# A change to a kernel

A Trainium2 kernel in Tile. Each change is traced through the code before it is run; then its result is given, and at the end why.

## The kernel

This version passes the check below.

~~~python
from contextlib import ExitStack
import concourse.bass as bass
import concourse.tile as tile
from concourse import mybir
from concourse.bass import ts
from concourse.masks import make_identity
from concourse._compat import with_exitstack
from concourse.ap import dram_disjoint_views
F32 = mybir.dt.float32
I32 = mybir.dt.int32
AF = mybir.ActivationFunctionType
ALU = mybir.AluOpType
AX = mybir.AxisListType
@with_exitstack
def kernel_body(
    ctx: ExitStack,
    tc: tile.TileContext,
    x: bass.AP,
    w_qkv: bass.AP,
    b_qkv: bass.AP,
    w_out: bass.AP,
    b_out: bass.AP,
    W: bass.AP,
    router_w: bass.AP,
    w1: bass.AP,
    b1: bass.AP,
    w2: bass.AP,
    b2: bass.AP,
    out: bass.AP,
):
    nc = tc.nc
    P = 128
    B, C, S = x.shape
    E, D, FF = w1.shape
    INNER = w_out.shape[0]
    DK = 64
    SCALE = DK ** (-0.5)
    NCC = C // P
    NT = S // P
    NH2 = S // 512
    NPAIR = INNER // P
    NFC = FF // P
    GROUPS = [[0, 1, 2, 3], [4, 5, 6], [7]]
    WROW = NCC * FF + NFC * D + NFC + D
    NWB = 3
    dram = ctx.enter_context(tc.tile_pool(name="dram", bufs=1, space=bass.MemoryType.DRAM))
    const = ctx.enter_context(tc.tile_pool(name="const", bufs=1))
    one = ctx.enter_context(tc.tile_pool(name="one", bufs=1))
    two = ctx.enter_context(tc.tile_pool(name="two", bufs=2))
    four = ctx.enter_context(tc.tile_pool(name="four", bufs=4))
    small = ctx.enter_context(tc.tile_pool(name="small", bufs=6))
    rowp = ctx.enter_context(tc.tile_pool(name="rowp", bufs=6))
    keep = ctx.enter_context(tc.tile_pool(name="keep", bufs=6))
    ps_big = ctx.enter_context(tc.tile_pool(name="ps_big", bufs=3, space=bass.MemoryType.PSUM))
    ps_acc = ctx.enter_context(tc.tile_pool(name="ps_acc", bufs=2, space=bass.MemoryType.PSUM))
    def big(name):
        return ps_big.tile([P, 1024], F32, tag="big", name=name)
    def acc(name):
        return ps_acc.tile([P, 512], F32, tag="acc", name=name)
    def load_x(b):
        xT = two.tile([P, NCC, S], F32, tag="xT", name=f"xT_{b}")
        nc.sync.dma_start(xT, x[b].rearrange("(cc p) s -> p cc s", p=P))
        return xT
    wqkv = const.tile([P, NCC, 3, INNER], F32, name="wqkv")
    w_src = w_qkv.rearrange("(cc p) (h t d) -> p cc t h d", p=P, t=3, d=DK)
    for t in range(3):
        for cc in range(NCC):
            nc.sync.dma_start(
                wqkv[:, cc, t, :].rearrange("p (h d) -> p h d", d=DK), w_src[:, cc, t]
            )
    next_x = load_x(0)
    b_src = b_qkv.rearrange("(h t d) -> t h d", t=3, d=DK)
    b_rows = four.tile([NPAIR, 2, P], F32, tag="xb", name="b_rows")
    for t in range(2):
        nc.sync.dma_start(
            b_rows[:, t, :].rearrange("g (h d) -> g h d", d=DK),
            b_src[t].rearrange("(g h) d -> g h d", h=2),
        )
    b_v = const.tile([P, INNER], F32, name="b_v")
    nc.sync.dma_start(
        b_v.rearrange("p (h d) -> p h d", d=DK), b_src[2].partition_broadcast(P)
    )
    wo = const.tile([P, NPAIR, C], F32, name="wo")
    nc.sync.dma_start(wo, w_out.rearrange("(g p) c -> p g c", p=P))
    b_o = const.tile([P, C], F32, name="b_o")
    nc.sync.dma_start(b_o, b_out.partition_broadcast(P))
    W_rows = two.tile([P, NCC, D], F32, tag="tr", name="W_rows")
    nc.gpsimd.dma_start(W_rows, W.rearrange("(ec p) d -> p ec d", p=P))
    r_rows = four.tile([E, D], F32, tag="hb", name="r_rows")
    nc.gpsimd.dma_start(r_rows, router_w)
    b1_rows = four.tile([E * NFC, P], F32, tag="vs", name="b1_rows")
    nc.gpsimd.dma_start(b1_rows, b1.rearrange("e (fc p) -> (e fc) p", p=P))
    ident = const.tile([P, P], F32, name="ident")
    make_identity(nc, ident)
    rank = const.tile([P, NT, E], F32, name="rank")
    for e in range(E):
        nc.gpsimd.memset(rank[:, :, e : e + 1], float(E - e))
    e_iota = const.tile([P, E], F32, name="e_iota")
    nc.gpsimd.iota(
        e_iota, [[1, E]], base=0, channel_multiplier=0, allow_small_or_imprecise_dtypes=True
    )
    NBMAX = max(2 * len(g) * NT + E - 1 for g in GROUPS)
    b_iota = const.tile([P, NBMAX], F32, name="b_iota")
    nc.gpsimd.iota(
        b_iota, [[1, NBMAX]], base=0, channel_multiplier=0, allow_small_or_imprecise_dtypes=True
    )
    p_iota = const.tile([P, 1], F32, name="p_iota")
    nc.gpsimd.iota(
        p_iota, [[1, 1]], base=0, channel_multiplier=1, allow_small_or_imprecise_dtypes=True
    )
    ones = const.tile([P, P], F32, name="ones")
    nc.gpsimd.memset(ones, 1.0)
    before = const.tile([P, P], F32, name="before")
    nc.gpsimd.affine_select(
        before,
        ones,
        pattern=[[1, P]],
        base=0,
        channel_multiplier=-1,
        compare_op=ALU.is_gt,
        fill=0.0,
    )
    later = const.tile([P, E, NT], F32, name="later")
    nc.gpsimd.memset(later, 1.0)
    nc.gpsimd.memset(later[:, :, 0:1], 0.0)
    zero = const.tile([P, 2 * D], F32, name="zero")
    nc.gpsimd.memset(zero, 0.0)
    wpack = dram.tile([E * P, WROW], F32, name="wpack")
    wp = wpack.rearrange("(e p) c -> e p c", p=P)
    for dc in range(NCC):
        nc.gpsimd.dma_start(
            wp[:, :, ts(dc, FF)], w1.rearrange("e (dc p) f -> dc e p f", p=P)[dc]
        )
    for fc in range(NFC):
        at = NCC * FF
        nc.gpsimd.dma_start(
            wp[:, :, at + fc * D : at + (fc + 1) * D],
            w2.rearrange("e (fc p) d -> fc e p d", p=P)[fc],
        )
    at = NCC * FF + NFC * D + NFC
    for e in range(E):
        nc.gpsimd.dma_start(wp[e, :, at : at + D], b2[e].partition_broadcast(P))
    wbs = [const.tile([P, WROW], F32, name=f"wb_{i}") for i in range(NWB)]
    ps = acc("ps_bqk")
    for t in range(2):
        nc.tensor.transpose(ps[:, ts(t, NPAIR)], b_rows[:, t, :], ident[:NPAIR, :NPAIR])
    b_qk = const.tile([P, 2, NPAIR], F32, name="b_qk")
    nc.vector.tensor_copy(b_qk.rearrange("p t g -> p (t g)"), ps[:, : 2 * NPAIR])
    ps = acc("ps_W")
    for ec in range(NCC):
        for dc in range(NCC):
            nc.tensor.transpose(
                ps[:, dc * D + ec * P : dc * D + (ec + 1) * P], W_rows[:, ec, ts(dc, P)], ident
            )
    WT = const.tile([P, NCC, D], F32, name="WT")
    nc.vector.tensor_copy(WT.rearrange("p dc e -> p (dc e)"), ps)
    ps = acc("ps_r")
    for dc in range(NCC):
        nc.tensor.transpose(ps[:, ts(dc, E)], r_rows[:, ts(dc, P)], ident[:E, :E])
    rT = const.tile([P, NCC, E], F32, name="rT")
    nc.vector.tensor_copy(rT.rearrange("p dc e -> p (dc e)"), ps[:, : NCC * E])
    ps = acc("ps_b1")
    nc.tensor.transpose(ps[:, : E * NFC], b1_rows, ident[: E * NFC, : E * NFC])
    b1T = const.tile([P, E * NFC], F32, name="b1T")
    nc.vector.tensor_copy(b1T, ps[:, : E * NFC])
    at = NCC * FF + NFC * D
    nc.sync.dma_start(
        wpack.rearrange("(e p) c -> p e c", p=P)[:, :, at : at + NFC],
        b1T.rearrange("p (e fc) -> p e fc", fc=NFC),
    )
    def bcast(t, n):
        return t.unsqueeze(2).to_broadcast([P, NT, n])
    def layer_norm(t, dst, eps, name):
        mv = small.tile([P, NT, 2], F32, tag="mv", name=f"mv_{name}")
        for i in range(NT):
            st = small.tile([P, nc.vector.BN_STATS_DIM], F32, tag="st", name=f"st_{name}_{i}")
            nc.vector.bn_stats(st, t[:, i, :])
            nc.vector.bn_aggr(mv[:, i, :], st)
        rstd = small.tile([P, NT], F32, tag="rstd", name=f"rstd_{name}")
        nc.vector.tensor_scalar_add(rstd, mv[:, :, 1], eps)
        nc.scalar.activation(rstd, rstd, AF.Sqrt)
        nc.vector.reciprocal(rstd, rstd)
        for i in range(NT):
            nc.vector.tensor_scalar(
                dst[:, i, :], t[:, i, :], mv[:, i, 0:1], rstd[:, i : i + 1], ALU.subtract, ALU.mult
            )
    def to_channels(t, dst, name):
        for cc in range(NCC):
            pt = big(f"pt_{name}_{cc}")
            for i in range(NT):
                nc.tensor.transpose(pt[:, ts(i, P)], t[:, i, ts(cc, P)], ident)
            nc.vector.tensor_copy(dst[:, cc, :], pt)
    def project(b, xT, g, t):
        pq = big(f"pqk_{b}_{g}_{t}")
        for cc in range(NCC):
            for n in range(NH2):
                nc.tensor.matmul(
                    pq[:, ts(n, 512)],
                    wqkv[:, cc, t, ts(g, P)],
                    xT[:, cc, ts(n, 512)],
                    start=(cc == 0),
                    stop=(cc == NCC - 1),
                )
        dst = two.tile([P, S], F32, tag=f"qk{t}", name=f"qk{t}_{b}_{g}")
        nc.vector.tensor_scalar(
            dst, pq, b_qk[:, t, g : g + 1], SCALE if t == 0 else 1.0, ALU.add, ALU.mult
        )
        return dst
    def values(b, xT):
        v = one.tile([P, NT, INNER], F32, tag="v", name=f"v_{b}")
        for i in range(0, NT, 2):
            pv = big(f"pv_{b}_{i}")
            for j in range(2):
                for cc in range(NCC):
                    nc.tensor.matmul(
                        pv[:, ts(j, 512)],
                        xT[:, cc, ts(i + j, P)],
                        wqkv[:, cc, 2, :],
                        start=(cc == 0),
                        stop=(cc == NCC - 1),
                    )
            for j in range(2):
                nc.vector.tensor_add(v[:, i + j, :], pv[:, ts(j, 512)], b_v)
        return v
    def head_scores(b, g, j, q, k, v):
        sums = small.tile([P, 2], F32, tag="sums", name=f"sums_{b}_{g}_{j}")
        exps = []
        pss = []
        for h in range(2):
            pss.append(big(f"psc_{b}_{g}_{j}_{h}"))
        for n in range(NH2):
            for h in range(2):
                r = slice(h * DK, (h + 1) * DK)
                nc.tensor.matmul(
                    pss[h][:, ts(n, 512)], k[r, ts(j, P)], q[r, ts(n, 512)], start=True, stop=True
                )
        for h in range(2):
            nmax = small.tile([P, 1], F32, tag="nmax", name=f"nmax_{b}_{g}_{j}_{h}")
            nc.vector.tensor_reduce(nmax, pss[h], AX.X, ALU.max, negate=True)
            ex = four.tile([P, 1024], F32, tag="exps", name=f"ex_{b}_{g}_{j}_{h}")
            nc.scalar.activation(
                ex, pss[h], AF.Exp, bias=nmax, scale=1.0, accum_out=sums[:, h : h + 1]
            )
            exps.append(ex)
        rs = small.tile([P, 2], F32, tag="rs", name=f"rs_{b}_{g}_{j}")
        nc.vector.reciprocal(rs, sums)
        vs = four.tile([P, 2, DK], F32, tag="vs", name=f"vs_{b}_{g}_{j}")
        nc.vector.tensor_mul(
            vs,
            v[:, j, ts(g, P)].rearrange("p (h d) -> p h d", d=DK),
            rs.unsqueeze(2).to_broadcast([P, 2, DK]),
        )
        return exps, vs
    def head_values(j, exps, vs, po):
        for n in range(NH2):
            for h in range(2):
                nc.tensor.matmul(
                    po[n][h * DK : (h + 1) * DK, :],
                    vs[:, h, :],
                    exps[h][:, ts(n, 512)],
                    start=(j == 0),
                    stop=(j == NT - 1),
                )
    def layer0(b, xT):
        v = values(b, xT)
        res = one.tile([P, NPAIR, S], F32, tag="res", name=f"res_{b}")
        pending = None
        def finish(g, j, exps, vs, po):
            head_values(j, exps, vs, po)
            if j == NT - 1:
                for n in range(NH2):
                    nc.scalar.copy(res[:, g, ts(n, 512)], po[n])
        for g in range(NPAIR):
            q = project(b, xT, g, 0)
            k = project(b, xT, g, 1)
            po = None
            for j in range(NT):
                exps, vs = head_scores(b, g, j, q, k, v)
                if pending is not None:
                    finish(*pending)
                if po is None:
                    po = [acc(f"po_{b}_{g}_{n}") for n in range(NH2)]
                pending = (g, j, exps, vs, po)
        finish(*pending)
        t1 = two.tile([P, NT, C], F32, tag="t1", name=f"t1_{b}")
        for i in range(NT):
            pr = acc(f"pr_{b}_{i}")
            for g in range(NPAIR):
                nc.tensor.matmul(
                    pr[:, :C], res[:, g, ts(i, P)], wo[:, g, :], start=(g == 0), stop=False
                )
            for cc in range(NCC):
                nc.tensor.matmul(
                    pr[:, ts(cc, P)], xT[:, cc, ts(i, P)], ident, start=False, stop=(cc == NCC - 1)
                )
            nc.vector.tensor_add(t1[:, i, :], pr[:, :C], b_o)
        return t1
    def attend(b, t1):
        n1 = one.tile([P, NT, D], F32, tag="n", name=f"n1_{b}")
        layer_norm(t1, n1, 1e-5, f"a{b}")
        nT = one.tile([P, NCC, S], F32, tag="nT", name=f"nT_{b}")
        to_channels(n1, nT, f"n1_{b}")
        xa = one.tile([P, NCC, S], F32, tag="xa", name=f"xa_{b}")
        for ec in range(NCC):
            px = big(f"px_{b}_{ec}")
            for dc in range(NCC):
                for n in range(NH2):
                    nc.tensor.matmul(
                        px[:, ts(n, 512)],
                        WT[:, dc, ts(ec, P)],
                        nT[:, dc, ts(n, 512)],
                        start=(dc == 0),
                        stop=(dc == NCC - 1),
                    )
            nc.vector.tensor_copy(xa[:, ec, :], px)
        t2 = t1
        def scores(i):
            psc = big(f"ps1_{b}_{i}")
            for ec in range(NCC):
                for n in range(NH2):
                    nc.tensor.matmul(
                        psc[:, ts(n, 512)],
                        xa[:, ec, ts(i, P)],
                        nT[:, ec, ts(n, 512)],
                        start=(ec == 0),
                        stop=(ec == NCC - 1),
                    )
            nmax = small.tile([P, 1], F32, tag="nmax", name=f"nmax1_{b}_{i}")
            nc.vector.tensor_reduce(nmax, psc, AX.X, ALU.max, negate=True)
            ex = four.tile([P, 1024], F32, tag="exps", name=f"ex1_{b}_{i}")
            ssum = small.tile([P, 1], F32, tag="ssum", name=f"ssum_{b}_{i}")
            nc.scalar.activation(ex, psc, AF.Exp, bias=nmax, scale=1.0, accum_out=ssum)
            return ex, ssum
        def mix(i, ex, ssum):
            pt = big(f"pa_{b}_{i}")
            for m in range(NT):
                nc.tensor.transpose(pt[:, ts(m, P)], ex[:, ts(m, P)], ident)
            aT = two.tile([P, S], F32, tag="tr", name=f"aT_{b}_{i}")
            nc.vector.tensor_copy(aT, pt)
            py = acc(f"py_{b}_{i}")
            for m in range(NT):
                nc.tensor.matmul(
                    py[:, :D], aT[:, ts(m, P)], n1[:, m, :], start=(m == 0), stop=(m == NT - 1)
                )
            rs = small.tile([P, 1], F32, tag="rs1", name=f"rs1_{b}_{i}")
            nc.vector.reciprocal(rs, ssum)
            nc.vector.scalar_tensor_tensor(
                t2[:, i, :], py[:, :D], rs, t1[:, i, :], ALU.mult, ALU.add
            )
        pending = None
        for i in range(NT):
            now = (i, *scores(i))
            if pending is not None:
                mix(*pending)
            pending = now
        mix(*pending)
        return t2
    def gates(b, nT):
        pl = acc(f"pl_{b}")
        for i in range(NT):
            for dc in range(NCC):
                nc.tensor.matmul(
                    pl[:, ts(i, E)],
                    nT[:, dc, ts(i, P)],
                    rT[:, dc, :],
                    start=(dc == 0),
                    stop=(dc == NCC - 1),
                )
        def tmp(tag):
            return small.tile([P, NT, E], F32, tag=tag, name=f"{tag}_{b}", bufs=1)
        def col(tag):
            return small.tile([P, NT], F32, tag=tag, name=f"{tag}_{b}", bufs=1)
        pl3 = pl[:, : NT * E].rearrange("p (i e) -> p i e", e=E)
        m = col("g_m")
        nc.vector.tensor_reduce(m, pl3, AX.X, ALU.max)
        p = tmp("g_p")
        nc.vector.tensor_sub(p, pl3, bcast(m, E))
        nc.scalar.activation(p, p, AF.Exp)
        z = col("g_z")
        nc.vector.tensor_reduce(z, p, AX.X, ALU.add)
        nc.vector.reciprocal(z, z)
        nc.vector.tensor_mul(p, p, bcast(z, E))
        def first_of_max(src, tag):
            top, best = col(f"{tag}_top"), col(f"{tag}_best")
            hot = tmp(f"{tag}_hot")
            nc.vector.tensor_reduce(top, src, AX.X, ALU.max)
            nc.vector.tensor_tensor(hot, src, bcast(top, E), ALU.is_equal)
            nc.vector.tensor_mul(hot, hot, rank)
            nc.vector.tensor_reduce(best, hot, AX.X, ALU.max)
            nc.vector.tensor_tensor(hot, hot, bcast(best, E), ALU.is_equal)
            return top, hot
        top1, hot1 = first_of_max(p, "g_1")
        rest = tmp("g_rest")
        nc.vector.scalar_tensor_tensor(rest, hot1, -2.0, p, ALU.mult, ALU.add)
        top2, hot2 = first_of_max(rest, "g_2")
        total = col("g_total")
        nc.vector.tensor_add(total, top1, top2)
        nc.vector.tensor_scalar_max(total, total, 1e-12)
        nc.vector.reciprocal(total, total)
        gate = keep.tile([P, 2, NT], F32, tag="gate", name=f"gate_{b}")
        nc.vector.tensor_mul(gate[:, 0], top1, total)
        nc.vector.tensor_mul(gate[:, 1], top2, total)
        return gate, (hot1, hot2)
    class Group:
        def __init__(self, n, items):
            self.n, self.items = n, items
            self.cap = len(items) * S
            self.nb = 2 * len(items) * NT + E - 1
            self.rows = dram.tile([E * self.cap, D], F32, name=f"rows_{n}")
            self.views = dram_disjoint_views(self.rows, 2 * NT * len(items))
            self.y = dram.tile([self.nb * P, D], F32, name=f"y_{n}")
            self.sums = [dram.tile([P, NT, D], F32, name=f"sums_{b}") for b in items]
            self.counts = None
            self.kept = {}
            per = E * self.cap // (2 * P)
            for c in range(0, per, 32):
                nc.sync.dma_start(
                    self.rows.rearrange("(p c r) d -> p c (r d)", p=P, r=2)[:, c : c + 32],
                    zero.unsqueeze(1).to_broadcast([P, 32, 2 * D]),
                )
    def dispatch(b, t2, group):
        n2 = one.tile([P, NT, D], F32, tag="n", name=f"n2_{b}")
        layer_norm(t2, n2, 1e-5, f"f{b}")
        nT = one.tile([P, NCC, S], F32, tag="nT", name=f"n2T_{b}")
        to_channels(n2, nT, f"n2_{b}")
        gate, hots = gates(b, nT)
        def tmp(tag):
            return small.tile([P, NT, E], F32, tag=tag, name=f"{tag}_{b}", bufs=1)
        both = tmp("d_both")
        nc.vector.tensor_add(both, hots[0], hots[1])
        pc = acc(f"pc_{b}")
        flat = both.rearrange("p i e -> p (i e)")
        nc.tensor.matmul(pc[:, : NT * E], before, flat, start=True, stop=True)
        pn = acc(f"pn_{b}")
        nc.tensor.matmul(pn[:, : NT * E], ones, flat, start=True, stop=True)
        per = small.tile([P, E, NT], F32, tag="d_per", name=f"d_per_{b}", bufs=1)
        nc.vector.tensor_copy(per, pn[:, : NT * E].rearrange("p (i e) -> p e i", e=E))
        upto = small.tile([P, E, NT], F32, tag="d_upto", name=f"d_upto_{b}", bufs=1)
        nc.vector.tensor_tensor_scan(
            upto.rearrange("p e i -> p (e i)"),
            later.rearrange("p e i -> p (e i)"),
            per.rearrange("p e i -> p (e i)"),
            0.0,
            ALU.mult,
            ALU.add,
        )
        rows = tmp("d_rows")
        nc.vector.tensor_sub(rows.rearrange("p i e -> p e i"), upto, per)
        nc.vector.tensor_add(
            rows, rows, pc[:, : NT * E].rearrange("p (i e) -> p i e", e=E)
        )
        counts = keep.tile([P, E], F32, tag="counts", name=f"counts_{b}")
        if group.counts is None:
            nc.vector.tensor_copy(counts, upto[:, :, NT - 1])
        else:
            nc.vector.tensor_add(
                rows, rows, group.counts.unsqueeze(1).to_broadcast([P, NT, E])
            )
            nc.vector.tensor_add(counts, group.counts, upto[:, :, NT - 1])
        group.counts = counts
        kept = []
        for k in range(2):
            hot = hots[k]
            sel = tmp("d_sel")
            nc.vector.tensor_mul(sel, hot, rows)
            row = keep.tile([P, NT], F32, tag=f"row{k}", name=f"row{k}_{b}")
            nc.vector.tensor_reduce(row, sel, AX.X, ALU.add)
            nc.vector.tensor_mul(sel, hot, e_iota.unsqueeze(1).to_broadcast([P, NT, E]))
            exp = keep.tile([P, NT], F32, tag=f"exp{k}", name=f"exp{k}_{b}")
            nc.vector.tensor_reduce(exp, sel, AX.X, ALU.add)
            to = small.tile([P, NT], F32, tag="d_to", name=f"d_to_{b}_{k}", bufs=2)
            nc.vector.scalar_tensor_tensor(to, exp, float(group.cap), row, ALU.mult, ALU.add)
            at = small.tile([P, NT], I32, tag="d_at", name=f"d_at_{b}_{k}", bufs=2)
            nc.vector.tensor_copy(at, to)
            kept.append((row, exp, at))
        for i in range(NT):
            for k in range(2):
                at = kept[k][2]
                view = group.views[2 * (NT * group.items.index(b) + i) + k]
                nc.gpsimd.indirect_dma_start(
                    out=view[:, :],
                    out_offset=bass.IndirectOffsetOnAxis(ap=at[:, i : i + 1], axis=0),
                    in_=n2[:, i, :],
                    in_offset=None,
                )
        nc.gpsimd.tensor_add(t2, t2, n2)
        nc.sync.dma_start(group.sums[group.items.index(b)], t2)
        group.kept[b] = gate, [(row, exp) for row, exp, _ in kept]
    def plan(group):
        n, nb, cap = group.n, group.nb, group.cap
        counts = group.counts
        steps = cap // P
        def tmp(tag, shape, dtype=F32):
            return small.tile([P, *shape], dtype, tag=tag, name=f"{tag}_{n}", bufs=1)
        below = tmp("p_below", [E, steps])
        edge = tmp("p_edge", [steps])
        nc.vector.tensor_scalar_mul(edge, b_iota[:, :steps], float(P))
        nc.vector.tensor_tensor(
            below,
            counts.unsqueeze(2).to_broadcast([P, E, steps]),
            edge.unsqueeze(1).to_broadcast([P, E, steps]),
            ALU.is_gt,
        )
        blocks = tmp("p_blocks", [E])
        nc.vector.tensor_reduce(blocks, below, AX.X, ALU.add)
        ends = tmp("p_ends", [E])
        nc.vector.tensor_tensor_scan(ends, ones[:, :E], blocks, 0.0, ALU.mult, ALU.add)
        first = keep.tile([P, E], F32, tag="first", name=f"first_{n}", bufs=2)
        nc.vector.tensor_sub(first, ends, blocks)
        mine = tmp("p_mine", [nb, E])
        of = b_iota[:, :nb].unsqueeze(2).to_broadcast([P, nb, E])
        nc.vector.tensor_tensor(
            mine, of, ends.unsqueeze(1).to_broadcast([P, nb, E]), ALU.is_ge
        )
        e_of = tmp("p_e", [nb])
        nc.vector.tensor_reduce(e_of, mine, AX.X, ALU.add)
        nc.vector.tensor_scalar_min(e_of, e_of, float(E - 1))
        nc.vector.tensor_tensor(
            mine,
            e_of.unsqueeze(2).to_broadcast([P, nb, E]),
            e_iota.unsqueeze(1).to_broadcast([P, nb, E]),
            ALU.is_equal,
        )
        base = tmp("p_base", [E])
        nc.vector.tensor_scalar(base, first, -float(P), p_iota, ALU.mult, ALU.add)
        last = tmp("p_last", [E])
        nc.vector.tensor_scalar(last, counts, 1.0, -1.0, ALU.max, ALU.add)
        work = tmp("p_work", [nb, E])
        lo, hi = tmp("p_lo", [nb]), tmp("p_hi", [nb])
        for dst, src in ((lo, base), (hi, last)):
            nc.vector.tensor_mul(work, mine, src.unsqueeze(1).to_broadcast([P, nb, E]))
            nc.vector.tensor_reduce(dst, work, AX.X, ALU.add)
        nc.vector.scalar_tensor_tensor(lo, b_iota[:, :nb], float(P), lo, ALU.mult, ALU.add)
        nc.vector.tensor_tensor(lo, lo, hi, ALU.min)
        nc.vector.scalar_tensor_tensor(lo, e_of, float(cap), lo, ALU.mult, ALU.add)
        row_at = keep.tile([P, NBMAX], I32, tag="row_at", name=f"row_at_{n}", bufs=2)
        nc.vector.tensor_copy(row_at[:, :nb], lo)
        nc.vector.tensor_scalar(hi, e_of, float(P), p_iota, ALU.mult, ALU.add)
        same = tmp("p_same", [nb])
        nc.vector.tensor_tensor(
            same[:, NWB:], e_of[:, NWB:], e_of[:, : nb - NWB], ALU.is_equal
        )
        nc.vector.scalar_tensor_tensor(
            hi[:, NWB:], same[:, NWB:], float(E * P), hi[:, NWB:], ALU.mult, ALU.add
        )
        w_at = keep.tile([P, NBMAX], I32, tag="w_at", name=f"w_at_{n}", bufs=2)
        nc.vector.tensor_copy(w_at[:, :nb], hi)
        for b in group.items:
            gate, kept = group.kept[b]
            ats = []
            for k, (row, exp) in enumerate(kept):
                hot = small.tile([P, NT, E], F32, tag="d_sel", name=f"p_hot_{b}_{k}", bufs=1)
                nc.vector.tensor_tensor(
                    hot,
                    exp.unsqueeze(2).to_broadcast([P, NT, E]),
                    e_iota.unsqueeze(1).to_broadcast([P, NT, E]),
                    ALU.is_equal,
                )
                nc.vector.tensor_mul(
                    hot, hot, first.unsqueeze(1).to_broadcast([P, NT, E])
                )
                to = small.tile([P, NT], F32, tag="d_to", name=f"p_to_{b}_{k}", bufs=2)
                nc.vector.tensor_reduce(to, hot, AX.X, ALU.add)
                nc.vector.scalar_tensor_tensor(to, to, float(P), row, ALU.mult, ALU.add)
                at = keep.tile([P, NT], I32, tag=f"yat{k}", name=f"yat{k}_{b}")
                nc.vector.tensor_copy(at, to)
                ats.append(at)
            group.kept[b] = gate, ats
        return row_at, w_at
    def experts(group):
        n = group.n
        row_at, w_at = plan(group)
        def fetch(b):
            wb = wbs[b % NWB]
            nc.gpsimd.indirect_dma_start(
                out=wb[:, :],
                out_offset=None,
                in_=wpack[:, :],
                in_offset=bass.IndirectOffsetOnAxis(ap=w_at[:, b : b + 1], axis=0),
                bounds_check=E * P - 1,
                oob_is_err=False,
            )
            xr = rowp.tile([P, D], F32, tag="xr", name=f"xr_{n}_{b}")
            nc.gpsimd.indirect_dma_start(
                out=xr[:, :],
                out_offset=None,
                in_=group.rows[:, :],
                in_offset=bass.IndirectOffsetOnAxis(ap=row_at[:, b : b + 1], axis=0),
            )
            px = big(f"px_{n}_{b}")
            for dc in range(NCC):
                nc.tensor.transpose(px[:, ts(dc, P)], xr[:, ts(dc, P)], ident)
            xb = four.tile([P, NCC, P], F32, tag="xb", name=f"xb_{n}_{b}")
            nc.vector.tensor_copy(xb.rearrange("p c t -> p (c t)"), px[:, : NCC * P])
            return xb
        def hidden(b, xb):
            wb = wbs[b % NWB]
            ph = big(f"ph_{n}_{b}")
            for fc in range(NFC):
                for dc in range(NCC):
                    nc.tensor.matmul(
                        ph[:, ts(fc, P)],
                        wb[:, dc * FF + fc * P : dc * FF + (fc + 1) * P],
                        xb[:, dc, :],
                        start=(dc == 0),
                        stop=(dc == NCC - 1),
                    )
            hT = four.tile([P, NFC, P], F32, tag="hb", name=f"hb_{n}_{b}")
            at = NCC * FF + NFC * D
            for fc in range(NFC):
                nc.scalar.activation(
                    hT[:, fc, :],
                    ph[:, ts(fc, P)],
                    AF.Gelu,
                    bias=wb[:, at + fc : at + fc + 1],
                    scale=1.0,
                )
            return hT
        def collect(b, hT):
            wb = wbs[b % NWB]
            py = acc(f"pe_{n}_{b}")
            at = NCC * FF
            for fc in range(NFC):
                nc.tensor.matmul(
                    py[:, :D],
                    hT[:, fc, :],
                    wb[:, at + fc * D : at + (fc + 1) * D],
                    start=(fc == 0),
                    stop=(fc == NFC - 1),
                )
            at += NFC * D + NFC
            yb = four.tile([P, D], F32, tag="yb", name=f"yb_{n}_{b}")
            nc.vector.tensor_add(yb, py[:, :D], wb[:, at : at + D])
            nc.sync.dma_start(group.y[ts(b, P), :], yb)
        line = [None, None]
        for b in range(group.nb + 2):
            if line[1] is not None:
                collect(*line[1])
            line[1] = (line[0][0], hidden(*line[0])) if line[0] is not None else None
            line[0] = (b, fetch(b)) if b < group.nb else None
    def results(group):
        for b in group.items:
            gate, ats = group.kept[b]
            sums = group.sums[group.items.index(b)]
            total = one.tile([P, NT, D], F32, tag="n", name=f"o_{b}")
            nc.sync.dma_start(total, sums)
            for i in range(NT):
                for k in range(2):
                    yk = four.tile([P, D], F32, tag="yk", name=f"yk{k}_{b}_{i}")
                    nc.gpsimd.indirect_dma_start(
                        out=yk[:, :],
                        out_offset=None,
                        in_=group.y[:, :],
                        in_offset=bass.IndirectOffsetOnAxis(ap=ats[k][:, i : i + 1], axis=0),
                    )
                    nc.vector.scalar_tensor_tensor(
                        total[:, i, :],
                        yk,
                        gate[:, k, i : i + 1],
                        total[:, i, :],
                        ALU.mult,
                        ALU.add,
                    )
            for cc in range(NCC):
                pt = big(f"pout_{b}_{cc}")
                for i in range(NT):
                    nc.tensor.transpose(pt[:, ts(i, P)], total[:, i, ts(cc, P)], ident)
                oT = two.tile([P, S], F32, tag="tr", name=f"oT_{b}_{cc}")
                nc.vector.tensor_copy(oT, pt)
                nc.sync.dma_start(out[b, ts(cc, P), :], oT)
    groups = [Group(n, items) for n, items in enumerate(GROUPS)]
    waiting = []
    for b in range(B):
        group = next(g for g in groups if b in g.items)
        xT = next_x
        if b + 1 < B:
            next_x = load_x(b + 1)
        t1 = layer0(b, xT)
        t2 = attend(b, t1)
        dispatch(b, t2, group)
        for g in waiting:
            experts(g)
            results(g)
        waiting = [group] if b == group.items[-1] else []
    for g in waiting:
        experts(g)
        results(g)
_INS = [
    "x",
    "L0_conv_w_qkv",
    "L0_conv_b_qkv",
    "L0_conv_w_out",
    "L0_conv_b_out",
    "L1_attn_W",
    "L1_ffn_router_w",
    "L1_ffn_w1",
    "L1_ffn_b1",
    "L1_ffn_w2",
    "L1_ffn_b2",
]
def kernel(**inputs):
    import numpy as _np
    import concourse.bacc as _bacc
    from concourse.bass_utils import run_bass_kernel_spmd as _run
    nc = _bacc.Bacc("TRN2", target_bir_lowering=False, num_devices=1)
    shape = inputs["x"].shape
    flat = (shape[0], shape[1], shape[2] * shape[3])
    arrays, args = {}, []
    for name in _INS:
        a = _np.ascontiguousarray(inputs[name])
        if name == "x":
            a = a.reshape(flat)
        arrays[f"in_{name}_dram"] = a
        args.append(
            nc.dram_tensor(
                f"in_{name}_dram", a.shape, mybir.dt.from_np(a.dtype), kind="ExternalInput"
            ).ap()
        )
    args.append(nc.dram_tensor("out_0_dram", flat, F32, kind="ExternalOutput").ap())
    with tile.TileContext(nc) as tc:
        kernel_body(tc, *args)
    r = _run(nc, [arrays], core_ids=[0])
    return r.results[0]["out_0_dram"].reshape(shape)
~~~

## The check

Each version is built for the chip and then run in the instruction-level simulator with its race detector on. The run must end, and the outputs must be finite and agree with the reference within bounds. A version can fail by a data race, a semaphore race, a deadlock, NaN or inf, wrong values, a read of memory that it has not written, or a refusal by the build. The simulator fills memory that was never written with NaN and refuses most reads of bytes that still belong to an earlier tile. Tile gives a tile its slot at its first write; tiles of one tag take their slots in the order in which the code first writes them, while other ready work may be reordered; a deadlock over slots is found when the kernel is built.

## Change 1, to the kernel above

~~~diff
--- before.py
+++ after.py
@@ -40,7 +40,9 @@
     NH2 = S // 512
     NPAIR = INNER // P
     NFC = FF // P
-    GROUPS = [[0, 1, 2, 3], [4, 5, 6], [7]]
+    GROUPS = [list(range(B - 1)), [B - 1]]
+    R = 2
+    BR = R * P
     WROW = NCC * FF + NFC * D + NFC + D
     NWB = 3
     dram = ctx.enter_context(tc.tile_pool(name="dram", bufs=1, space=bass.MemoryType.DRAM))
@@ -49,7 +51,7 @@
     two = ctx.enter_context(tc.tile_pool(name="two", bufs=2))
     four = ctx.enter_context(tc.tile_pool(name="four", bufs=4))
     small = ctx.enter_context(tc.tile_pool(name="small", bufs=6))
-    rowp = ctx.enter_context(tc.tile_pool(name="rowp", bufs=6))
+    rowp = ctx.enter_context(tc.tile_pool(name="rowp", bufs=3))
     keep = ctx.enter_context(tc.tile_pool(name="keep", bufs=6))
     ps_big = ctx.enter_context(tc.tile_pool(name="ps_big", bufs=3, space=bass.MemoryType.PSUM))
     ps_acc = ctx.enter_context(tc.tile_pool(name="ps_acc", bufs=2, space=bass.MemoryType.PSUM))
@@ -70,7 +72,7 @@
             )
     next_x = load_x(0)
     b_src = b_qkv.rearrange("(h t d) -> t h d", t=3, d=DK)
-    b_rows = four.tile([NPAIR, 2, P], F32, tag="xb", name="b_rows")
+    b_rows = two.tile([NPAIR, 2, P], F32, tag="xb", name="b_rows")
     for t in range(2):
         nc.sync.dma_start(
             b_rows[:, t, :].rearrange("g (h d) -> g h d", d=DK),
@@ -86,7 +88,7 @@
     nc.sync.dma_start(b_o, b_out.partition_broadcast(P))
     W_rows = two.tile([P, NCC, D], F32, tag="tr", name="W_rows")
     nc.gpsimd.dma_start(W_rows, W.rearrange("(ec p) d -> p ec d", p=P))
-    r_rows = four.tile([E, D], F32, tag="hb", name="r_rows")
+    r_rows = two.tile([E, D], F32, tag="hb", name="r_rows")
     nc.gpsimd.dma_start(r_rows, router_w)
     b1_rows = four.tile([E * NFC, P], F32, tag="vs", name="b1_rows")
     nc.gpsimd.dma_start(b1_rows, b1.rearrange("e (fc p) -> (e fc) p", p=P))
@@ -99,7 +101,7 @@
     nc.gpsimd.iota(
         e_iota, [[1, E]], base=0, channel_multiplier=0, allow_small_or_imprecise_dtypes=True
     )
-    NBMAX = max(2 * len(g) * NT + E - 1 for g in GROUPS)
+    NBMAX = max(2 * len(g) * S // BR + E - 1 for g in GROUPS)
     b_iota = const.tile([P, NBMAX], F32, name="b_iota")
     nc.gpsimd.iota(
         b_iota, [[1, NBMAX]], base=0, channel_multiplier=0, allow_small_or_imprecise_dtypes=True
@@ -107,6 +109,10 @@
     p_iota = const.tile([P, 1], F32, name="p_iota")
     nc.gpsimd.iota(
         p_iota, [[1, 1]], base=0, channel_multiplier=1, allow_small_or_imprecise_dtypes=True
+    )
+    r_iota = const.tile([P, 1], F32, name="r_iota")
+    nc.gpsimd.iota(
+        r_iota, [[1, 1]], base=0, channel_multiplier=R, allow_small_or_imprecise_dtypes=True
     )
     ones = const.tile([P, P], F32, name="ones")
     nc.gpsimd.memset(ones, 1.0)
@@ -123,7 +129,7 @@
     later = const.tile([P, E, NT], F32, name="later")
     nc.gpsimd.memset(later, 1.0)
     nc.gpsimd.memset(later[:, :, 0:1], 0.0)
-    zero = const.tile([P, 2 * D], F32, name="zero")
+    zero = one.tile([P, 2 * D], F32, tag="n", name="zero")
     nc.gpsimd.memset(zero, 0.0)
     wpack = dram.tile([E * P, WROW], F32, name="wpack")
     wp = wpack.rearrange("(e p) c -> e p c", p=P)
@@ -261,7 +267,7 @@
                     start=(j == 0),
                     stop=(j == NT - 1),
                 )
-    def layer0(b, xT):
+    def layer0(b, xT, between):
         v = values(b, xT)
         res = one.tile([P, NPAIR, S], F32, tag="res", name=f"res_{b}")
         pending = None
@@ -281,8 +287,10 @@
                 if po is None:
                     po = [acc(f"po_{b}_{g}_{n}") for n in range(NH2)]
                 pending = (g, j, exps, vs, po)
+            for group, item in between[g]:
+                results(group, [item])
         finish(*pending)
-        t1 = two.tile([P, NT, C], F32, tag="t1", name=f"t1_{b}")
+        t1 = one.tile([P, NT, C], F32, tag="t1", name=f"t1_{b}")
         for i in range(NT):
             pr = acc(f"pr_{b}_{i}")
             for g in range(NPAIR):
@@ -405,10 +413,10 @@
         def __init__(self, n, items):
             self.n, self.items = n, items
             self.cap = len(items) * S
-            self.nb = 2 * len(items) * NT + E - 1
+            self.nb = 2 * self.cap // BR + E - 1
             self.rows = dram.tile([E * self.cap, D], F32, name=f"rows_{n}")
             self.views = dram_disjoint_views(self.rows, 2 * NT * len(items))
-            self.y = dram.tile([self.nb * P, D], F32, name=f"y_{n}")
+            self.y = dram.tile([self.nb * BR, D], F32, name=f"y_{n}")
             self.sums = [dram.tile([P, NT, D], F32, name=f"sums_{b}") for b in items]
             self.counts = None
             self.kept = {}
@@ -489,12 +497,12 @@
     def plan(group):
         n, nb, cap = group.n, group.nb, group.cap
         counts = group.counts
-        steps = cap // P
+        steps = cap // BR
         def tmp(tag, shape, dtype=F32):
             return small.tile([P, *shape], dtype, tag=tag, name=f"{tag}_{n}", bufs=1)
         below = tmp("p_below", [E, steps])
         edge = tmp("p_edge", [steps])
-        nc.vector.tensor_scalar_mul(edge, b_iota[:, :steps], float(P))
+        nc.vector.tensor_scalar_mul(edge, b_iota[:, :steps], float(BR))
         nc.vector.tensor_tensor(
             below,
             counts.unsqueeze(2).to_broadcast([P, E, steps]),
@@ -522,16 +530,13 @@
             ALU.is_equal,
         )
         base = tmp("p_base", [E])
-        nc.vector.tensor_scalar(base, first, -float(P), p_iota, ALU.mult, ALU.add)
-        last = tmp("p_last", [E])
-        nc.vector.tensor_scalar(last, counts, 1.0, -1.0, ALU.max, ALU.add)
+        nc.vector.tensor_scalar(base, first, -float(BR), r_iota, ALU.mult, ALU.add)
         work = tmp("p_work", [nb, E])
         lo, hi = tmp("p_lo", [nb]), tmp("p_hi", [nb])
-        for dst, src in ((lo, base), (hi, last)):
-            nc.vector.tensor_mul(work, mine, src.unsqueeze(1).to_broadcast([P, nb, E]))
-            nc.vector.tensor_reduce(dst, work, AX.X, ALU.add)
-        nc.vector.scalar_tensor_tensor(lo, b_iota[:, :nb], float(P), lo, ALU.mult, ALU.add)
-        nc.vector.tensor_tensor(lo, lo, hi, ALU.min)
+        nc.vector.tensor_mul(work, mine, base.unsqueeze(1).to_broadcast([P, nb, E]))
+        nc.vector.tensor_reduce(lo, work, AX.X, ALU.add)
+        nc.vector.scalar_tensor_tensor(lo, b_iota[:, :nb], float(BR), lo, ALU.mult, ALU.add)
+        nc.vector.tensor_scalar_min(lo, lo, float(cap - R))
         nc.vector.scalar_tensor_tensor(lo, e_of, float(cap), lo, ALU.mult, ALU.add)
         row_at = keep.tile([P, NBMAX], I32, tag="row_at", name=f"row_at_{n}", bufs=2)
         nc.vector.tensor_copy(row_at[:, :nb], lo)
@@ -561,7 +566,7 @@
                 )
                 to = small.tile([P, NT], F32, tag="d_to", name=f"p_to_{b}_{k}", bufs=2)
                 nc.vector.tensor_reduce(to, hot, AX.X, ALU.add)
-                nc.vector.scalar_tensor_tensor(to, to, float(P), row, ALU.mult, ALU.add)
+                nc.vector.scalar_tensor_tensor(to, to, float(BR), row, ALU.mult, ALU.add)
                 at = keep.tile([P, NT], I32, tag=f"yat{k}", name=f"yat{k}_{b}")
                 nc.vector.tensor_copy(at, to)
                 ats.append(at)
@@ -580,18 +585,19 @@
                 bounds_check=E * P - 1,
                 oob_is_err=False,
             )
-            xr = rowp.tile([P, D], F32, tag="xr", name=f"xr_{n}_{b}")
+            xr = rowp.tile([P, R, D], F32, tag="xr", name=f"xr_{n}_{b}")
             nc.gpsimd.indirect_dma_start(
-                out=xr[:, :],
+                out=xr.rearrange("p r d -> p (r d)"),
                 out_offset=None,
                 in_=group.rows[:, :],
                 in_offset=bass.IndirectOffsetOnAxis(ap=row_at[:, b : b + 1], axis=0),
             )
             px = big(f"px_{n}_{b}")
             for dc in range(NCC):
-                nc.tensor.transpose(px[:, ts(dc, P)], xr[:, ts(dc, P)], ident)
-            xb = four.tile([P, NCC, P], F32, tag="xb", name=f"xb_{n}_{b}")
-            nc.vector.tensor_copy(xb.rearrange("p c t -> p (c t)"), px[:, : NCC * P])
+                for r in range(R):
+                    nc.tensor.transpose(px[:, ts(dc * R + r, P)], xr[:, r, ts(dc, P)], ident)
+            xb = two.tile([P, NCC, BR], F32, tag="xb", name=f"xb_{n}_{b}")
+            nc.vector.tensor_copy(xb.rearrange("p c t -> p (c t)"), px[:, : NCC * BR])
             return xb
         def hidden(b, xb):
             wb = wbs[b % NWB]
@@ -599,18 +605,18 @@
             for fc in range(NFC):
                 for dc in range(NCC):
                     nc.tensor.matmul(
-                        ph[:, ts(fc, P)],
+                        ph[:, ts(fc, BR)],
                         wb[:, dc * FF + fc * P : dc * FF + (fc + 1) * P],
                         xb[:, dc, :],
                         start=(dc == 0),
                         stop=(dc == NCC - 1),
                     )
-            hT = four.tile([P, NFC, P], F32, tag="hb", name=f"hb_{n}_{b}")
+            hT = two.tile([P, NFC, BR], F32, tag="hb", name=f"hb_{n}_{b}")
             at = NCC * FF + NFC * D
             for fc in range(NFC):
                 nc.scalar.activation(
                     hT[:, fc, :],
-                    ph[:, ts(fc, P)],
+                    ph[:, ts(fc, BR)],
                     AF.Gelu,
                     bias=wb[:, at + fc : at + fc + 1],
                     scale=1.0,
@@ -620,26 +626,31 @@
             wb = wbs[b % NWB]
             py = acc(f"pe_{n}_{b}")
             at = NCC * FF
-            for fc in range(NFC):
-                nc.tensor.matmul(
-                    py[:, :D],
-                    hT[:, fc, :],
-                    wb[:, at + fc * D : at + (fc + 1) * D],
-                    start=(fc == 0),
-                    stop=(fc == NFC - 1),
-                )
+            for r in range(R):
+                for fc in range(NFC):
+                    nc.tensor.matmul(
+                        py[:, ts(r, D)],
+                        hT[:, fc, ts(r, P)],
+                        wb[:, at + fc * D : at + (fc + 1) * D],
+                        start=(fc == 0),
+                        stop=(fc == NFC - 1),
+                    )
             at += NFC * D + NFC
-            yb = four.tile([P, D], F32, tag="yb", name=f"yb_{n}_{b}")
-            nc.vector.tensor_add(yb, py[:, :D], wb[:, at : at + D])
-            nc.sync.dma_start(group.y[ts(b, P), :], yb)
+            yb = two.tile([P, R, D], F32, tag="yb", name=f"yb_{n}_{b}")
+            nc.vector.tensor_add(
+                yb,
+                py.rearrange("p (r d) -> p r d", d=D),
+                wb[:, at : at + D].unsqueeze(1).to_broadcast([P, R, D]),
+            )
+            nc.sync.dma_start(group.y[ts(b, BR), :].rearrange("(p r) d -> p r d", r=R), yb)
         line = [None, None]
         for b in range(group.nb + 2):
             if line[1] is not None:
                 collect(*line[1])
             line[1] = (line[0][0], hidden(*line[0])) if line[0] is not None else None
             line[0] = (b, fetch(b)) if b < group.nb else None
-    def results(group):
-        for b in group.items:
+    def results(group, items):
+        for b in items:
             gate, ats = group.kept[b]
             sums = group.sums[group.items.index(b)]
             total = one.tile([P, NT, D], F32, tag="n", name=f"o_{b}")
@@ -666,7 +677,7 @@
                 for i in range(NT):
                     nc.tensor.transpose(pt[:, ts(i, P)], total[:, i, ts(cc, P)], ident)
                 oT = two.tile([P, S], F32, tag="tr", name=f"oT_{b}_{cc}")
-                nc.vector.tensor_copy(oT, pt)
+                nc.scalar.copy(oT, pt)
                 nc.sync.dma_start(out[b, ts(cc, P), :], oT)
     groups = [Group(n, items) for n, items in enumerate(GROUPS)]
     waiting = []
@@ -675,16 +686,18 @@
         xT = next_x
         if b + 1 < B:
             next_x = load_x(b + 1)
-        t1 = layer0(b, xT)
+        between = [[] for _ in range(NPAIR)]
+        for g in waiting:
+            experts(g)
+            for at, item in enumerate(g.items):
+                between[at * NPAIR // len(g.items)].append((g, item))
+        t1 = layer0(b, xT, between)
         t2 = attend(b, t1)
         dispatch(b, t2, group)
-        for g in waiting:
-            experts(g)
-            results(g)
         waiting = [group] if b == group.items[-1] else []
     for g in waiting:
         experts(g)
-        results(g)
+        results(g, g.items)
 _INS = [
     "x",
     "L0_conv_w_qkv",
~~~

### Trace

**Step 1. The diff in order.**
- `GROUPS` becomes `[range(B-1)], [B-1]`; `R = 2`, `BR = 256`.
- `rowp` bufs go 6 to 3, while `xr` doubles to `[P, R, D]`.
- `b_rows` and `r_rows` move from pool `four` to `two` (tags `xb`, `hb`).
- `NBMAX` is counted in blocks of 256; new `r_iota` holds 2p.
- `zero` moves from `const` to `one`, tag `n`.
- `layer0` takes `between` and calls `results` after each head pair; `t1` goes from 2 bufs to 1.
- `Group.nb` and `y` are sized by `BR`.
- `plan`: steps, edges, `base` and the y indices use `BR`, the clamp uses `R`; `last` is gone.
- `fetch`, `hidden`, `collect` handle 256 rows; tags `xb`, `hb`, `yb` have 2 bufs.
- `results` takes items and copies on ScalarE; the main loop runs `experts` before `layer0`.
- Pool `keep` is not altered: `bufs=6`.

**Step 2. Sizes.** The old groups name items 0 to 7, so B = 8. `pq[:, ts(n, 512)]` in a 1024-wide tile with `ps_big` gives S = 1024, NT = 8. `ps_W` holds NCC*D = 512, so C = D = 256, NCC = 2. INNER is 512, NPAIR 4. E and FF are not printed; E = 8 and NFC = 4 fit `ph` of 1024 columns (4*256), and are used only as an illustration. Group 0 is now items 0 to 6, cap = 7168; group 1 is item 7, cap = 1024.

**Step 3. Space.** `xr`: 6*1 KiB against 3*2 KiB. `xb`: 4*1 against 2*2. `hb` and `yb` likewise keep their totals. `t1` loses 8 KiB, `zero` loses 2 KiB, and `nb` falls from 71 to 63. The total shrinks, so there is no refusal for space here.

**Step 4. Do block counts and indices hold?** nb = 2*7168//256 + 7 = 63. The sum of ceil(count/256) over 8 experts with 14336 rows is at most floor((14336 + 8*255)/256) = 63. For block b and partition p, `lo` = (b - first)*256 + 2p; the last real block of a full expert gives 27*256 + 254 = 7166 = cap - R, so the clamp only moves surplus blocks. The gather then takes rows `lo` and `lo+1`, inside the expert's region. Rows never scattered were zero-filled: per = 224, seven trips of 32; for group 1, per = 32, one trip. The transfer of 512 elements per index over rows of 256 depends on builder behaviour that the lines do not print.

**Step 5. Is the row order kept through the expert?** `px` columns dc*256 + r*128 + p hold row 2p + r. `xb[:, dc, :]` is 256 columns in the same order; `hT[:, fc, ts(r, P)]` yields partition p for row 2p + r; `yb[p, r]` is stored at `(p r)`. The y index is first*256 + row. These agree.

**Step 6. PSUM.** In `ph`, fc 0 and fc 1 share a bank. Each group runs start and stop before the next starts, so the second `first_mm` clears bits of a finished group only, which the Trainium skill's PSUM page says leaves data alone. `py` with r = 0 then r = 1 is the same. `py` viewed as `[P, 2, 256]` is one PSUM input beside an SBUF one, which is legal. `nc.scalar.copy(oT, pt)` reads PSUM and writes SBUF, legal for ScalarE.

**Step 7. `zero` in tag `n`.** Its memset comes first; its readers are the DMAs in `Group.__init__`, none of which needs an `n` tile. `n1_0` waits for them and they can finish. Closed.

**Step 8. Do the kept tiles of seven items fit six slots?** `keep` has `bufs=6`, and `gate`, `row0`, `row1`, `exp0`, `exp1` are allocated once per item with no `bufs` of their own. Old group 0 had four items; the largest need was within six. Now `row0_0` to `row0_6` belong to one group. `row0_k` is read in `dispatch` by `scalar_tensor_tensor(to, exp, ..., row, ...)`, and again in `plan`, by `scalar_tensor_tensor(to, to, float(BR), row, ...)`. `plan(group)` is called only from `experts`, after `dispatch(6)`. So on reaching item 6, `row0_0` to `row0_5` fill all six slots, and `row0_6` needs `row0_0` released.

**Step 9. Can reordering let `plan` read `row0_0` first?** Its read needs `first`, which comes from `counts_6`. `counts_6` is computed from `upto` before the `for k` loop and does not need `row0_6`. So the data dependence alone would allow it. The scratch tags need a look.

- In `dispatch(6)`, k = 0: `sel = tmp("d_sel")`, bufs=1, is written by `tensor_mul(sel, hot, rows)`. Its reader is `tensor_reduce(row, sel, ...)`, the first write of `row0_6`, which has no slot.
- In `plan`, item 0, k = 0: `hot = small.tile(..., tag="d_sel", name="p_hot_0_0", bufs=1)`, the same pool and tag.

Tiles of one tag are first written in code order, so `p_hot_0_0` comes after both `d_sel` tiles of item 6. The first of those cannot be released until `row0_6` is written. `row0_6` waits for the read of `row0_0` in `plan`, that read takes `to`, and `to` is reduced from `p_hot_0_0`. The ring closes: `row0_6` → release of `row0_0` → `p_hot_0_0` → release of `d_sel` of item 6 → `row0_6`. No reordering breaks it.

**Step 10. The sibling tags.** `exp0_6` meets the same ring, since `exp0_0` is read in `plan` to build `p_hot_0_0`. `gate_6` waits for `results` of item 0, which needs y, hence every scatter of item 6, hence `at`, hence `row0_6`; `gate_6` alone is not needed by that chain, so it adds a long wait rather than its own ring. `yat0_6` is similar: it waits for `results` of item 0, while the experts do not need it.

**Step 11. Remaining places.** `between[at * 4 // 7]` spreads items as 0,0,1,1,2,2,3, so all seven are served. `results` uses `n`, `tr` and `big`, which `layer0` does not hold across the call in tag `n`; `pending` holds `exps`, `vs` and `acc` tiles, none of them used by `results`. `t1` with one slot: `t1_1` waits for the last reads of `t2` in `dispatch(0)`, which do not need `t1_1`. No further ring is visible in these places.

**Step 12. Weighing.** Arithmetic, layout and PSUM use hold. The slot ring over `row0` and `d_sel` is certain on every schedule and is met while the schedule is built, before any value is computed. The forecast is a deadlock over slots reported at build.

Verdict before the run: it deadlocks (chance of passing: 4 in 100).

### Result

The version deadlocked.

~~~text
DeadlockException: Deadlock detected!
Tile o_0_12531 (needed by I-12532, InstDMACopy from kernel.py::657) is waiting for a slot of tag 'n' of pool 'one' (bufs=1); all of that tag's slots are held by n2_6_10071.
Tile gate_6_10178 (needed by I-10179, InstTensorTensor from kernel.py::409) is waiting for a slot of tag 'gate' of pool 'keep' (bufs=6); all of that tag's slots are held by gate_0_1545, gate_1_2983, gate_2_4422, gate_3_5861, gate_4_7300, gate_5_8739.
Tile d_sel_6_10208 (needed by I-10209, InstTensorTensor from kernel.py::473) is waiting for a slot of tag 'd_sel' of pool 'small' (bufs=1); all of that tag's slots are held by d_sel_6_10197.
Tile row0_6_10199 (needed by I-10200, InstTensorReduce from kernel.py::475) is waiting for a slot of tag 'row0' of pool 'keep' (bufs=6); all of that tag's slots are held by row0_0_1565, row0_1_3004, row0_2_4443, row0_3_5882, row0_4_7321, row0_5_8760.
If the tiles on a line above must be live at the same time, raise bufs= for their tag or give some of them another tag.
  line 733, in kernel: with tile.TileContext(nc) as tc:
~~~

## Trying a fix

Steps 8 and 9 found this fault: `row0_6` lacks a slot while `row0_0` to `row0_5` fill `bufs=6`, and `d_sel_6_10208` waits behind `d_sel_6_10197`. `gate_6` and `o_0` are waits from step 10's side. Pool `keep` must hold all seven items of a group.

~~~diff
--- before.py
+++ after.py
@@ -53,5 +53,5 @@
     small = ctx.enter_context(tc.tile_pool(name="small", bufs=6))
     rowp = ctx.enter_context(tc.tile_pool(name="rowp", bufs=3))
-    keep = ctx.enter_context(tc.tile_pool(name="keep", bufs=6))
+    keep = ctx.enter_context(tc.tile_pool(name="keep", bufs=max(len(g) for g in GROUPS)))
     ps_big = ctx.enter_context(tc.tile_pool(name="ps_big", bufs=3, space=bass.MemoryType.PSUM))
     ps_acc = ctx.enter_context(tc.tile_pool(name="ps_acc", bufs=2, space=bass.MemoryType.PSUM))
~~~

Seven slots let `row0_6`, `exp0_6`, `gate_6` and `yat0_6` be written without a release. Item 7 reuses slots whose last readers, `plan` and `results` of group 0, stand before `dispatch(7)`. The extra slots cost a few hundred bytes per partition, against about 10 KiB saved by `t1` and `zero`. What remains is what the deadlock hid: the gather of 512 elements per index over rows of 256, and any later ring. That risk is moderate. Chance of passing: 86 in 100.

The patched version passed the check.

The run confirms that seven slots per `keep` tag are enough to finish the build, and that the gather, the clamp and the one-slot `t1` pass in the simulator; the patched version was not run on a chip. The patch cures the fault for the check. It takes back no part of the change and costs only a little space. The count of one group's length relies on `experts` and `results` of a group standing before the next `dispatch`. The check asks for no other edit.

## Why change 1 failed

The deciding rule is that tiles of one tag are first written in code order, and that a slot is held until its tile's readers are done. The first half is in the check's text; the message shows the held slots. The link through `p_hot_0_0` is not printed there and comes from the code.

Before the change, a group held at most four items and one further item was dispatched before `experts`, so at most five item tiles of one `keep` tag had to be live at once.

On a chip. The build stops while the instructions are being ordered, so no program exists and nothing reaches a chip.

The trace in hindsight. Steps 8 and 9 decided it, and they hold. Step 10 rightly treated `gate_6` as a wait and not as the ring; that `gate` alone would get through is not run. The `o_0` wait on `n2_6` was not named, though it follows from step 10's chain of scatters. Step 2's E and FF were assumed, and step 4 left open the gather of two rows per index; the patched version, which keeps that gather, settles it for the simulator only.

To carry over. When a change enlarges a group whose tiles are kept until a later pass over the whole group, count the tiles live per tag against that pool's `bufs`, or against the tiles' own `bufs` where they have one, and where the count is larger, check whether the reader that releases a slot depends on the blocked write, for instance through its data, through the code order of first writes within a tag, or through a tag whose slots stay held until that write is done.
